# A change to a kernel

A Trainium2 kernel in raw Bass. Each change is traced through the code before it is run; then its result is given, and at the end why.

## The inputs

From the reference program:

~~~python
kernel_name = 'mk_hybrid_d4_jaxref_r8_c849c6'
~~~

The reference program's inputs, by name, type and shape:

~~~text
L0_attn_a_x: float32 [2, 1024, 128]
L0_attn_a_Wq: float32 [128, 128]
L0_attn_a_bq: float32 [128]
L0_attn_a_Wk: float32 [128, 128]
L0_attn_a_bk: float32 [128]
L0_attn_a_Wv: float32 [128, 128]
L0_attn_a_bv: float32 [128]
L0_attn_a_Wo: float32 [128, 128]
L0_attn_a_bo: float32 [128]
L0_attn_b_Wq: float32 [128, 128]
L0_attn_b_Wk: float32 [128, 32]
L0_attn_b_Wv: float32 [128, 32]
L0_attn_b_Wo: float32 [128, 128]
L0_ffn_w1: float32 [128, 512]
L0_ffn_b1: float32 [512]
L0_ffn_w2: float32 [512, 128]
L0_ffn_b2: float32 [128]
L1_attn_a_ln1_w: float32 [128]
L1_attn_a_ln1_b: float32 [128]
L1_attn_a_conv_w: float32 [128, 1, 4]
L1_attn_a_conv_b: float32 [128]
L1_attn_a_qk_w: float32 [128, 128]
L1_attn_a_v_w: float32 [128, 128]
L1_attn_a_g_w: float32 [128, 128]
L1_attn_a_g_b: float32 [128]
L1_attn_a_o_w: float32 [128, 128]
L1_attn_a_onorm_w: float32 [128]
L1_attn_a_onorm_b: float32 [128]
L1_attn_a_gamma_attn: float32 [16, 1, 1]
L1_attn_a_ln2_w: float32 [128]
L1_attn_a_ln2_b: float32 [128]
L1_attn_a_gate_w: float32 [512, 128]
L1_attn_a_up_w: float32 [512, 128]
L1_attn_a_down_w: float32 [128, 512]
L1_attn_a_gamma1: float32 [128]
L1_attn_a_gamma2: float32 [128]
L1_attn_b_Wq: float32 [128, 128]
L1_attn_b_bq: float32 [128]
L1_attn_b_Wk: float32 [128, 128]
L1_attn_b_bk: float32 [128]
L1_attn_b_Wv: float32 [128, 128]
L1_attn_b_bv: float32 [128]
L1_attn_b_Wo: float32 [128, 128]
L1_attn_b_bo: float32 [128]
L1_ffn_wqkv: float32 [2, 128, 1536]
L1_ffn_q_scale: float32 [2, 64]
L1_ffn_k_scale: float32 [2, 64]
L1_ffn_wo: float32 [2, 512, 128]
L1_ffn_ln_g: float32 [2, 128]
L1_ffn_ln_b: float32 [2, 128]
L1_ffn_w1: float32 [2, 128, 682]
L1_ffn_b1: float32 [2, 682]
L1_ffn_w2: float32 [2, 341, 128]
L1_ffn_b2: float32 [2, 128]
L2_attn_a_Wq: float32 [128, 128]
L2_attn_a_bq: float32 [128]
L2_attn_a_Wk: float32 [128, 128]
L2_attn_a_bk: float32 [128]
L2_attn_a_Wv: float32 [128, 128]
L2_attn_a_bv: float32 [128]
L2_attn_a_Wo: float32 [128, 128]
L2_attn_a_bo: float32 [128]
L2_attn_b_ln_g: float32 [128]
L2_attn_b_ln_b: float32 [128]
L2_attn_b_sq_w: float32 [128, 128]
L2_attn_b_sq_b: float32 [128]
L2_attn_b_srw_w: float32 [128, 128]
L2_attn_b_srw_b: float32 [128]
L2_attn_b_res_scale: float32 [1]
L2_attn_b_in_proj_w: float32 [128, 512]
L2_attn_b_conv_w: float32 [256, 4]
L2_attn_b_conv_b: float32 [256]
L2_attn_b_x_proj_w: float32 [256, 40]
L2_attn_b_dt_w: float32 [8, 256]
L2_attn_b_dt_b: float32 [256]
L2_attn_b_A_log: float32 [256, 16]
L2_attn_b_D: float32 [256]
L2_attn_b_out_proj_w: float32 [256, 128]
L2_ffn_W_fc: float32 [512, 128]
L2_ffn_ln_w: float32 [512]
L2_ffn_ln_b: float32 [512]
L2_ffn_W_proj: float32 [128, 512]
L3_attn_a_Wq: float32 [8, 128, 128]
L3_attn_a_bq: float32 [8, 128]
L3_attn_a_Wk: float32 [8, 128, 128]
L3_attn_a_bk: float32 [8, 128]
L3_attn_a_Wv: float32 [8, 128, 128]
L3_attn_a_bv: float32 [8, 128]
L3_attn_a_Wo: float32 [8, 128, 128]
L3_attn_a_bo: float32 [8, 128]
L3_attn_a_g1: float32 [8, 128]
L3_attn_a_be1: float32 [8, 128]
L3_attn_a_g2: float32 [8, 128]
L3_attn_a_be2: float32 [8, 128]
L3_attn_a_W1: float32 [8, 128, 512]
L3_attn_a_c1: float32 [8, 512]
L3_attn_a_W2: float32 [8, 512, 128]
L3_attn_a_c2: float32 [8, 128]
L3_attn_a_gf: float32 [128]
L3_attn_a_bef: float32 [128]
L3_attn_b_theta_log: float32 [64]
L3_attn_b_nu_log: float32 [64]
L3_attn_b_gamma_log: float32 [64]
L3_attn_b_B_re: float32 [64, 128]
L3_attn_b_B_im: float32 [64, 128]
L3_attn_b_C_re: float32 [128, 64]
L3_attn_b_C_im: float32 [128, 64]
L3_attn_b_D: float32 [128]
L3_ffn_ln1_scale: float32 [128]
L3_ffn_ln1_shift: float32 [128]
L3_ffn_wq: float32 [128, 128]
L3_ffn_wk: float32 [128, 128]
L3_ffn_wv: float32 [128, 128]
L3_ffn_wo: float32 [128, 128]
L3_ffn_bo: float32 [128]
L3_ffn_ln2_scale: float32 [128]
L3_ffn_ln2_shift: float32 [128]
L3_ffn_gate_w: float32 [128, 8]
L3_ffn_w1: float32 [8, 128, 256]
L3_ffn_w2: float32 [8, 128, 256]
L3_ffn_w3: float32 [8, 256, 128]
~~~

## The kernel

This version passes the check below. Parts that the changes do not touch are left out, as marked.

~~~python
import numpy as np
import concourse.bass as bass
from concourse import mybir
from contextlib import ExitStack
F32 = mybir.dt.float32
BF16 = mybir.dt.bfloat16
I32 = mybir.dt.int32
ACT = mybir.ActivationFunctionType
ALU = mybir.AluOpType
AX = mybir.AxisListType
PLAN = ["L0a", "L0f", "L0b", "L0f", "L1a", "L1f0", "L1f1", "L1b", "L1f0", "L1f1", "L2a", "L2f", "L2m", "L2f",
        "L3a0", "L3a1", "L3a2", "L3a3", "L3a4", "L3a5", "L3a6", "L3a7", "L3f", "L3l", "L3f"]
# ... lines 13 to 18 left out
def const_arrays():
# ... lines 20 to 27 left out
    return [("C", eye - np.float32(1 / 128)), ("AVG", np.full((128, 128), 1 / 128, np.float32)),
            ("ONE", np.ones((128, 128), np.float32)), ("I", eye), ("BLK8", blk(8)), ("BLK8C", blkc(8)), ("BLK64C", blkc(64)),
# ... lines 30 to 35 left out
def half_arrays():
# ... lines 37 to 43 left out
    return [("I", np.eye(128)), ("LOWQ", np.where(k <= i, 0, NEG)), ("LOWK", np.where(i <= k, 0, NEG)),
# ... lines 45 to 183 left out
def places(plan):
    at, where = 0, {}
    for sec in ["CST"] + plan:
# ... lines 187 to 189 left out
        for n, c, _ in layout(sec, None):
# ... lines 191 to 204 left out
    def on(self, key):
        return (None, 0) if COUNTING[0] else self.at[key]
# ... lines 207 to 210 left out
class Flags:
    def __init__(self, nc, ctx):
        self.nc, self.ctx, self.all, self.lines, self.engine = nc, ctx, {}, {}, None
# ... lines 214 to 217 left out
    def line_of(self, name):
        called = name if name in LINES else name.split("_")[0] + "_" + self.engine
# ... lines 220 to 233 left out
    def wait_ge(self, sem, value):
        if self.seen.get(id(sem), 0) < value:
            self.seen[id(sem)] = value
            self.e.wait_ge(sem, value)
def deal(places, items):
    return {item: places[n % len(places)] for n, item in enumerate(items)}
def drain(steps):
    for _ in steps:
# ... lines 242 to 248 left out
    wide = lambda p: (min(512, 128 * (p[1] + 1) - p[3]) if causal else 512) + 90
# ... lines 250 to 305 left out
def program(nc, plan, wall, half, pad, xin, out):
    where, _ = places(plan)
    ctx = ExitStack()
    with ctx:
        def sb(name, n):
            return ctx.enter_context(nc.sbuf_tensor(name, [128, n], F32))
# ... lines 312 to 316 left out
        H16 = ctx.enter_context(nc.sbuf_tensor("H16", [128, 1320], BF16))
# ... lines 318 to 324 left out
        PS = ctx.enter_context(nc.psum_tensor("PS", [128, 4096], F32))
        F = Flags(nc, ctx)
# ... lines 327 to 330 left out
        free = {}
        order = {causal: attention_order(causal) for causal in (False, True)}
        units_of = {causal: attention_units(causal) for causal in (False, True)}
        def bank(k, n=512):
            return PS[:, 512 * k:512 * k + n]
# ... lines 336 to 342 left out
        H = {"I": H16[:, 0:128], "LOWQ": H16[:, 128:256], "LOWK": H16[:, 256:384], "BAND": H16[:, 384:512], "BAND0": H16[:, 512:640],
             "EXP8": H16[0:48, 640:768], "EXP64": H16[0:24, 768:1280], "J8": H16[0:24, 1280:1288], "J32": H16[0:96, 1288:1320]}
# ... lines 345 to 363 left out
        def ln_pe(e, w, k, src, ready, chunks, A, B, sq=(0, 1, 2, 3), gap=0):
            for c in chunks:
# ... lines 366 to 368 left out
                for i in range(4):
                    if len(chunks) == 4:
                        t = mm(e, bank(A[c])[:, ts_(i)], (src[:, ts_(4 * c + i)], C("C")))
                    else:
                        t = e.transpose(bank(A[c])[:, ts_(i)], src[:, ts_(4 * c + i)], C("I"))
                t.then_inc(*F.ln_turned.up((k, c)))
                free[A[c]] = F.ln_normal.on((k, c))
            for _ in range(2 + gap):
                yield
            for c in chunks:
                w.wait_ge(*F.ln_normal.on((k, c)))
                w.wait_ge(*free[B[c]])
                for i in range(4):
                    t = e.transpose(bank(B[c])[:, ts_(i)], slot_of(sq[c])[:, ts_(i)], C("I"))
# ... lines 383 to 389 left out
        def ln_act(e, w, k, dst, chunks, A, B, g=None, b=None, sq=(0, 1, 2, 3), gap=0):
# ... lines 391 to 394 left out
            for _ in range(2 + gap):
# ... lines 396 to 403 left out
        def ln_dve(e, w, k, chunks, A, sq=(0, 1, 2, 3), gap=0):
# ... lines 405 to 419 left out
            for c in chunks:
                sums, mean, _ = ln_stats(c)
# ... lines 422 to 430 left out
            for c in chunks:
                _, mean, rstd = ln_stats(c)
# ... lines 433 to 436 left out
            for _ in range(2 + gap):
                yield
        def ln_pool(e, w, k, chunks, gap=0):
            share = 1.0 / 128.0 if len(chunks) == 4 else 1.0
            for c in chunks:
                _, mean, rstd = ln_stats(c)
# ... lines 443 to 446 left out
            for _ in range(3 + gap):
# ... lines 448 to 458 left out
        def twin_pe(e, w, s):
# ... lines 460 to 465 left out
            for inner in (1, 0):
                for c in ALL:
# ... lines 468 to 470 left out
                    for i in range(4):
                        t = e.transpose(twin_bank(c, inner)[:, ts_(i)], twin_slot(c, inner)[:, ts_(i)], C("I"))
# ... lines 473 to 541 left out
        def turned(e, p, f, n=16):
            for i in range(4):
                t = mm(e, p[0:3 * n, ts_(i)], (thirds(f, n)[:, i, :], H["I"]))
# ... lines 545 to 588 left out
        def la_pe(e, w, k, n, ready, W, chunks, banks, own, ones, added):
            pairs, bs, at = la_places(k, chunks, banks)
            _, _, _, _, num, rows = la_slots(chunks, own)
# ... lines 592 to 639 left out
            for c in chunks:
                b = at["turn", c]
                w.wait_ge(*F.la_rows.on((k, c)))
                mm(e, bank(b), (H["EXP8"], turned_rows(slot_of(rows[c])))).then_inc(*F.la_wide.up((k, c)))
# ... lines 644 to 656 left out
        def la_act(e, w, k, W, chunks, banks, own):
# ... lines 658 to 687 left out
            for _ in range(4):
# ... lines 689 to 810 left out
        def narrow_dve(e, w, k, c, banks, add):
            for _ in range(4):
# ... lines 813 to 896 left out
        def attention_pe(e, w, s, V, vhead, causal, wo, added):
            units = units_of[causal]
            for kind, n, *args in order[causal]:
                if kind == "max":
# ... lines 901 to 914 left out
                    if diag:
                        for g in range(2):
                            e.matmul(bank(ring(n + g))[:, m - 128:m], H["I"], H["LOWQ"], start=False, stop=True).then_inc(
# ... lines 918 to 920 left out
                if kind == "rows":
# ... lines 922 to 925 left out
                    for q2 in range(2):
                        for r2 in range(2):
                            l = MBT[:, 512 * ((i // 2) % 2) + 256 * q2 + 128 * r2:512 * ((i // 2) % 2) + 256 * q2 + 128 * r2 + 67]
                            t = mm(e, p[0:67, 256 * r2 + 128 * q2:256 * r2 + 128 * q2 + 128], (l, H["I"]))
                    t.then_inc(*F.at_max_turned.up((s, k, i)))
                    free[ring(n)] = F.at_max_rows.on((s, k, i))
                if kind == "front":
# ... lines 933 to 936 left out
                    sv = PS[:, 512 * ks:512 * ks + 1024].rearrange("p (j t) -> p j t", j=2)
# ... lines 938 to 944 left out
                    if diag:
                        for g in range(2):
                            t = e.matmul(sv[:, g, off:off + 128], H["I"], H["LOWK"], start=False, stop=True)
# ... lines 948 to 968 left out
                if kind == "finish":
# ... lines 970 to 973 left out
                    for i in range(4):
                        t = e.transpose(bank(p)[:, ts_(i)], slot(qc)[:, ts_(i)], C("I"))
                    t.then_inc(*F.at_sums_turned.up((s, k, qc)))
                    free[p] = F.at_divided.on((s, k, qc))
                if kind == "turn":
# ... lines 979 to 981 left out
                    for i in range(4):
                        t = e.transpose(bank(p)[:, ts_(i)], ATT[:, 4 * c + i, :], C("I"))
# ... lines 984 to 991 left out
        def attention_act(e, w, s, scale, causal):
            units = units_of[causal]
            for kind, n, *args in order[causal]:
# ... lines 995 to 1000 left out
                if kind == "front":
# ... lines 1002 to 1005 left out
                    sv = PS[:, 512 * ks:512 * ks + 1024].rearrange("p (j t) -> p j t", j=2)
# ... lines 1007 to 1099 left out
        ROPE = [("wq", "wqs", "cq", "sq", QP), ("wk", "wks", "ck", "sk", KP)]
# ... lines 1101 to 1121 left out
        def l0b_dve(e, w, s, W):
            w.wait_ge(*x_ready(s - 1, 3))
            e.memset(V4, 1.0).then_inc(*F.v_ones.up(s))
            for j in range(9):
                if j < 8:
                    c, side = divmod(j, 2)
                    _, _, tc, tsn, _ = ROPE[side]
# ... lines 1129 to 1243 left out
        def l1a_pe(e, w, s, W):
# ... lines 1245 to 1269 left out
            for c in ALL:
                w.wait_ge(*F.conv_rows.on((s, c)))
                mm(e, bank(c), (H["EXP8"], turned_rows(slot(4 + c)))).then_inc(*F.conv_wide.up((s, c)))
# ... lines 1273 to 1308 left out
        def l1a_dve(e, w, s, W):
# ... lines 1310 to 1338 left out
            first = slice(0, 1024)
            w.wait_ge(*F.conv_gate.on((s, 1)))
            w.wait_ge(*F.conv_v_copied.on((s, 1)))
            e.tensor_tensor(s1[:, first], v[:, first], g[:, first], ALU.mult).then_inc(*F.dve_step.up())
            w.wait_ge(*F.dve_step.newest())
            e.tensor_tensor(s1[:, first], s1[:, first], dec, ALU.mult).then_inc(*F.conv_decayed.up((s, 0)))
# ... lines 1345 to 1383 left out
                    for b in range(2):
                        w.wait_ge(*F.conv_rdecay.on(s))
                        w.wait_ge(*F.conv_k_unit.on((s, 2 * b + 1)))
                        e.tensor_tensor(h[:, 1024 * b:1024 * b + 1024], rdec, KPAD[:, b, 1:1025], ALU.mult).then_inc(*F.conv_scaled.up((s, b)))
                drain(ln_pool(e, w, (s, k), ALL))
            for c in ALL:
                w.wait_ge(*F.conv_x2.on((s, c)))
                e.tensor_tensor(X[:, cs(c)], X[:, cs(c)], x1[:, cs(c)], ALU.add).then_inc(*x_done[c].up(s))
        QH = big(2, 2).rearrange("p (r z t) -> p r z t", r=4, z=2)
        KH = big(4, 2).rearrange("p (r z t) -> p r z t", r=4, z=2)
        VH = big(6, 2).rearrange("p (t n) -> p t n", t=8)
        KB = big(8)[:, 0:256].rearrange("p (r t) -> p r t", r=4)
        VX = VXT[:, :].rearrange("p (t n) -> p t n", t=4)
        GH = [AR[:, 17152 + 512 * m:17664 + 512 * m] for m in range(3)]
        PW = [AR[:, 18688 + 256 * i:18944 + 256 * i].rearrange("p (g t) -> p g t", g=2) for i in range(4)]
        PTR = [AR[:, 19712 + 256 * i:19968 + 256 * i].rearrange("p (g t) -> p g t", g=2) for i in range(3)]
        PARTS = [AR[:, 22528 + 512 * i:23040 + 512 * i] for i in range(2)]
        OB = AR[:, 23552:25600].rearrange("p (r t) -> p r t", r=4)
        RN = SM[:, 128:256]
        NM = [SM[:, 8 + 8 * i:14 + 8 * i] for i in range(8)]
        PROJ = [("q", "sq", "sqs", "tqc", "tqs", QH), ("k", "sk", "sks", "tkc", "tks", KH)]
        ITEMS = [(r, z) for z in (1, 0) for r in range(4)]
        SLOTS = range(-16, 142)
        UNITS = 128
        def ln_slot(q):
            return 16 * q + 30 if q < 7 else 134
        def gate_slot(q):
            return 16 * q + 39 if q < 6 else (133, 138)[q - 6]
        def down_slot(q):
            return gate_slot(q) + (2 if q == 6 else 1)
        def l1f_dense(slot_):
            g, n = slot_ // 16 + 1, slot_ % 16
            first, second = [], []
            if 3 <= g and slot_ - 3 in [ln_slot(q) for q in range(8)]:
                first += [("back", q, 0) for q in range(8) if ln_slot(q) + 3 == slot_]
            if g < 8:
                for j, at in enumerate((0, 1, 2, 3, 5, 6, 9, 10)):
                    if n == at:
                        first += [("a", g, j)]
                second = [("norm", g, j) for j, at in enumerate((2, 3, 4, 4, 6, 7, 10, 11)) if n == at] + second
                if n == 11:
                    first += [("turn", g, 0)]
                wide = 12 if g else 13
                if n in (wide, wide + 1):
                    first += [("wide", g, 2 * (n - wide))]
                    second += [("wide", g, 2 * (n - wide) + 1)]
                second += [("v", g, j) for j, at in enumerate((8, 11, 14, 15) if g else (8, 11, 12, 12)) if n == at]
            for q in range(8):
                if slot_ == 16 * q + 20:
                    first += [("wo", q, 0)]
                if slot_ == ln_slot(q):
                    second += [("ln", q, 0)]
                if slot_ == gate_slot(q):
                    first += [("gate", q, 0), ("up", q, 0), ("gate", q, 1)]
                    second += [("up", q, 1), ("gate", q, 2), ("up", q, 2)]
                if slot_ == down_slot(q):
                    first += [("down", q, 0)]
            return first, second
        def l1f_banks():
            items = [x for u in SLOTS for part in l1f_dense(u) for x in part if x[0] not in ("norm", "ln", "back")]
            return deal((5, 6, 7), items)
        def unit(u):
            g, n = u // 16, u % 16
            return g, n // 4, n % 4
        def shift_act(e, w, k, src, ready, c):
            w.wait_ge(*ready)
            copy(e, big(1)[0:64, cs(c)], src[0:64, cs(c)]).then_inc(*F.half_copied.up(k))
        def shift_dve(e, w, k, src, ready, c):
            h, first = big(1), 512 * c + (1 if c % 2 == 0 else 0)
            w.wait_ge(*ready)
            if c % 2 == 0:
                e.memset(h[64:128, 512 * c:512 * c + 1], 0.0)
            e.tensor_copy(h[64:128, first:512 * c + 512], src[64:128, first - 1:512 * c + 511]).then_inc(*F.half_shifted.up(k))
        def score_at(u):
            return bank(u % 2, 256).rearrange("p (g t) -> p g t", g=2)
        TURNED = bank(2, 256).rearrange("p (g t) -> p g t", g=2)
        def l1f_weights(s):
            views = [weights(s), weights(s + 1)]
            return lambda g: views[g // 4]
        def l1f_pe(e, w, s, W0):
# ... lines 1464 to 1469 stand in the diff
                    c, Wg = g % 4, W(g)
                    if x in at:
                        k = at[x]
                        if name == "a" and j == 0:
                            w.wait_ge(*F.half_copied.on((s, 0, g)))
                            w.wait_ge(*F.half_shifted.on((s, 0, g)))
                        if name == "turn":
                            w.wait_ge(*F.head_parts.on((s, g)))
                        if name == "wide":
                            w.wait_ge(*F.head_rows.on((s, g)))
                        if name == "wo":
                            w.wait_ge(*F.win_o.on((s, g, 3)))
                        if name == "gate":
# ... lines 1483 to 1488 stand in the diff
                        mm(e, bank(k), (Wg(PROJ[z][0])[:, ts_(r)], h[:, cs(c)])).then_inc(*F.head_mm.up((s, g, j)))
                        free[k] = F.head_cos.on((s, g, j))
                    if name == "norm":
                        r, z = ITEMS[j]
                        w.wait_ge(*F.head_squared.on((s, g, j)))
                        if j % 4 == 0:
                            w.wait_ge(*free[4])
                        for i in range(4):
                            n = 32 * z + 8 * i + 2 * r
                            t = mm(e, bank(4)[:, n:n + 2], (slot(j % 4)[:, ts_(i)], C("BLK64C")))
                        t.then_inc(*F.head_norm.up((s, g, j)))
                        free[4] = F.head_norm_max.on((s, g, z))
                    if name == "v":
                        mm(e, bank(k), (h[:, ts_(4 * c + j)], Wg("v"))).then_inc(*F.head_v.up((s, g, j)))
                        free[k] = F.head_v_copied.on((s, g, j))
                    if name == "turn":
                        turned(e, bank(k), PARTS[g % 2], 8).then_inc(*F.head_turned.up((s, g)))
                        free[k] = F.head_rows.on((s, g))
                    if name == "wide":
                        mm(e, bank(k), (H["EXP64"][:, ts_(j)], turned_rows(PARTS[g % 2], 8))).then_inc(*F.head_wide.up((s, g, j)))
                        free[k] = F.head_k.on((s, g, j))
                    if name == "wo":
                        mm(e, bank(k), *[(Wg("wo")[:, ts_(r)], OB[:, r, :]) for r in range(4)]).then_inc(*F.win_wo.up((s, g)))
                        free[k] = F.win_x1.on((s, g))
                    if name == "ln":
                        next(norm[g])
                    if name == "back":
                        drain(norm[g])
                    if name == "gate":
                        mm(e, bank(k), (Wg("w1")[:, 384 + 128 * j:512 + 128 * j], h[:, cs(c)])).then_inc(*F.geglu_gate.up((s, g, j)))
                        free[k] = F.geglu_bent.on((s, g, j))
                    if name == "up":
                        mm(e, bank(k), (Wg("w1")[:, ts_(j)], h[:, cs(c)])).then_inc(*F.geglu_up.up((s, g, j)))
                        free[k] = F.geglu_h.on((s, g, j))
                    if name == "down":
                        mm(e, bank(k), *[(Wg("w2")[:, ts_(m)], GH[m]) for m in range(3)]).then_inc(*F.geglu_down.up((s, g)))
                        free[k] = F.geglu_x.on((s + g // 4, c))
            def scores(u, g):
                c, r, i = unit(u)
                z, sv, top, P = c % 2, score_at(u), c % 2 == 0 and i == 0, slice(64 * g, 64 * g + 64)
                q, k = QH[P, r, z, ts_(i)], KH[P, r, z, :]
                if g == 0:
                    e.matmul(bank(u % 2, 256), H["I"], H["BAND0" if top else "BAND"].unsqueeze(1).to_broadcast([128, 2, 128]), start=True, stop=False)
                e.matmul(sv[0:64, g, 0:64], q[:, 0:64], k[:, 128 * i:128 * i + 64], start=False, stop=(g == 1 and top))
                if not top:
                    e.matmul(sv[0:64, g, 64:128], q[:, 0:64], k[:, 128 * i - 64:128 * i] if i else KB[P, r, :], start=False, stop=(g == 1))
                return e.matmul(sv[64:128, g, :], q[:, 64:128], k[:, ts_(i)], start=False, stop=(g == 1))
            def values(u):
                c, r, i = unit(u)
                tb, tile, rows = PTR[u % 3], 4 * (c % 2) + i, slice(0, 64 if c % 2 == 0 and i == 0 else 128)
                for g in range(2):
                    d, o = slice(128 * r + 64 * g, 128 * r + 64 * g + 64), bank(3)[64 * g:64 * g + 64, ts_(i)]
                    e.matmul(o[:, 64:128], VH[:, tile, d], tb[:, g, 64:128], start=True, stop=True)
                    t = e.matmul(o[:, 0:64], VX[rows, i, d], tb[rows, g, 0:64], start=True, stop=True)
                return t
            def fill(n):
                w.wait_ge(*free[0])
                for _ in range(n):
                    e.matmul(bank(0), H["I"], H16[:, 0:512], start=True, stop=True)
            for u in SLOTS:
                first, second = l1f_dense(u)
                if u == 48:
                    begin(w, s + 1)
                if 0 <= u < UNITS:
                    g, r, i = unit(u)
                    if i == 0 and r == 0:
                        w.wait_ge(*F.head_k.on((s, g, 3)))
                        w.wait_ge(*F.head_sum.on((s, g, 7)))
                    if i == 0 and g % 2:
                        w.wait_ge(*F.head_tail.on((s, g)))
                    w.wait_ge(*(free[u] if u < 2 else F.win_exp.on((s, u - 2))))
                    scores(u, 0).then_inc(*F.win_score_one.up((s, u)))
                if 0 <= u - 4 < UNITS:
                    g, r, i = unit(u - 4)
                    w.wait_ge(*F.win_pt.on((s, u - 4)))
                    if i == 0:
                        w.wait_ge(*F.head_v_copied.on((s, g, 3)))
                        w.wait_ge(*free[3])
                    w.wait_ge(*F.win_vx.on((s, g, i)))
                    values(u - 4).then_inc(*F.win_pv.up((s, u - 4)))
                if 0 <= u < UNITS:
                    w.wait_ge(*F.win_score_one.on((s, u)))
                    scores(u, 1).then_inc(*F.win_score.up((s, u)))
                if 0 <= u - 4 < UNITS:
                    g, r, i = unit(u - 4)
# ... lines 1574 to 1579 stand in the diff
                    w.wait_ge(*(F.win_pt.on((s, u - 3)) if u >= 3 else free[2]))
                    for g in range(2):
                        t = e.transpose(TURNED[:, g, :], pw[:, g, :], C("I"))
                    t.then_inc(*F.win_turned.up((s, u - 2)))
                if u == -2:
                    fill(12)
                dense(second)
                if u == -1:
                    fill(8)
            free[0], free[1] = F.win_exp.on((s, UNITS - 2)), F.win_exp.on((s, UNITS - 1))
            free[2] = F.win_pt.on((s, UNITS - 1))
        def l1f_act(e, w, s, W0):
            h, x1, at, W = big(1), big(10), l1f_banks(), l1f_weights(s)
            norm = {q: ln_act(e, w, (s, q), h, [q % 4], {q % 4: 4}, {q % 4: 4}, W(q)("lg"), W(q)("lb"), {q % 4: 12 + (q + 1) % 2}) for q in range(8)}
            for c in ALL:
                shift_act(e, w, (s, 0, c), big(0), F.ln_out.on((s, c)), c)
            for u in SLOTS:
                first, second = l1f_dense(u)
                if u == 48:
                    begin(w, s + 1)
                if 0 <= u < UNITS:
                    g, r, i = unit(u)
                    nm, pw, sv = NM[u % 8], PW[u % 4], score_at(u)
                    rq = RN[:, 64 * (g % 2) + 8 * i + 2 * r:64 * (g % 2) + 8 * i + 2 * r + 2]
                    w.wait_ge(*F.win_bias.on((s, u)))
                    if u >= 4:
                        w.wait_ge(*F.win_turned.on((s, u - 4)))
                    for z in range(2):
                        t = e.activation(pw[:, z, :], sv[:, z, :], ACT.Exp, bias=nm[:, 2 + z:3 + z], scale=rq[:, z:z + 1], accum_out=nm[:, 4 + z:5 + z])
                    t.then_inc(*F.win_exp.up((s, u)))
                if 0 <= u - 4 < UNITS and u % 4 == 3:
                    g, r, i = unit(u - 4)
                    w.wait_ge(*F.win_pv.on((s, u - 4)))
                    if r == 0 and g:
                        w.wait_ge(*F.win_wo.on((s, g - 1)))
                    copy(e, OB[:, r, :], bank(3)).then_inc(*F.win_o.up((s, g, r)))
                for x in first + second:
                    name, g, j = x
                    if name == "a":
                        if 8 * g + j >= 4:
                            w.wait_ge(*F.head_norm.on((s, g, j - 4) if j >= 4 else (s, g - 1, j + 4)))
                        w.wait_ge(*F.head_mm.on((s, g, j)))
                        if 8 * g + j >= 2:
                            w.wait_ge(*swap_in[(j - 2) % 4].on((s, g, j - 2) if j >= 2 else (s, g - 1, j + 6)))
                        copy(e, RAW[j % 2], bank(at[x])).then_inc(*F.head_raw.up((s, g, j)))
                        e.activation(slot(j % 4), bank(at[x]), ACT.Square).then_inc(*F.head_squared.up((s, g, j)))
                    if name == "v":
                        w.wait_ge(*F.head_v.on((s, g, j)))
                        if g >= 2 and j == 3:
                            w.wait_ge(*F.win_vx.on((s, g - 1, 0)))
                        copy(e, VH[:, 4 * (g % 2) + j, :], bank(at[x])).then_inc(*F.head_v_copied.up((s, g, j)))
                    if name == "turn":
                        w.wait_ge(*F.head_turned.on((s, g)))
                        copy(e, turned_rows(PARTS[g % 2], 8), bank(at[x])[0:24, :]).then_inc(*F.head_rows.up((s, g)))
                    if name == "back":
                        drain(norm[g])
                    if name == "gate":
                        w.wait_ge(*F.geglu_gate.on((s, g, j)))
                        if g:
                            w.wait_ge(*F.geglu_down.on((s, g - 1)))
                        e.activation(GH[j], bank(at[x]), ACT.Gelu, bias=W(g)("b1")[:, 3 + j:4 + j]).then_inc(*F.geglu_bent.up((s, g, j)))
                for q in range(8):
                    if u == 16 * q + 21:
                        shift_act(e, w, (s, 1, q), x1, F.win_x1.on((s, q)), q % 4)
                    if u == down_slot(q) + 1 and q < 4:
                        shift_act(e, w, (s, 0, q + 4), big(0), F.geglu_x.on((s, q)), q)
        def l1f_dve(e, w, s, W0):
            x, h, x1, at, W = big(0), big(1), big(10), l1f_banks(), l1f_weights(s)
            norm = {q: ln_dve(e, w, (s, q), [q % 4], {q % 4: 4}, {q % 4: 12 + (q + 1) % 2}) for q in range(8)}
            roots = {}
            for c in ALL:
                shift_dve(e, w, (s, 0, c), x, F.ln_out.on((s, c)), c)
            def gated(items):
                for name, g, j in items:
                    if name == "up":
                        w.wait_ge(*F.geglu_up.on((s, g, j)))
                        w.wait_ge(*F.geglu_bent.on((s, g, j)))
                        stt(e, GH[j], bank(at[name, g, j]), W(g)("b1")[:, j:j + 1], GH[j], ALU.add, ALU.mult).then_inc(*F.geglu_h.up((s, g, j)))
            for u in SLOTS:
                if u == 48:
                    begin(w, s + 1)
                if 0 <= u < UNITS:
                    g, r, i = unit(u)
                    nm, rq = NM[u % 8], RN[:, 64 * (g % 2) + 8 * i + 2 * r:64 * (g % 2) + 8 * i + 2 * r + 2]
# ... lines 1664 to 1672 left out
                first, second = l1f_dense(u - 1) if u > -16 else ([], [])
                for item in first + second:
                    name, g, j = item
                    c = g % 4
                    if name == "a":
                        r, z = ITEMS[j]
                        _, scale, _, table, _, dst = PROJ[z]
# ... lines 1680 to 1706 left out
                for name, g, j in l1f_dense(u - 2)[0] if u > -15 else []:
                    if name == "a":
                        _, _, scale, _, table, _ = PROJ[ITEMS[j][1]]
                        w.wait_ge(*swap_in[j % 4].on((s, g, j)))
                        stt(e, slot(4 + j % 4), slot(4 + j % 4), W(g)(scale), W(g)(table)[:, cs(g % 2)], ALU.mult, ALU.mult).then_inc(*F.head_sin.up((s, g, j)))
                first, second = l1f_dense(u)
                gated(first)
                if 0 <= u - 2 < UNITS:
# ... lines 1715 to 1717 left out
                    e.tensor_copy(PTR[(u - 2) % 3], TURNED).then_inc(*F.win_pt.up((s, u - 2)))
# ... lines 1719 to 1739 left out
        def l1f_pool(e, w, s, W0):
            for u in SLOTS:
# ... lines 1742 to 1745 left out
                first, second = l1f_dense(u - 1) if u > -16 else ([], [])
# ... lines 1747 to 1784 left out
        def l2a_pe(e, w, s, W):
# ... lines 1786 to 1799 left out
            for u in range(len(ROWS) + 2):
                if u < len(ROWS):
                    b, i = ROWS[u]
                    ks, wide = 2 * (u % 2), 128 * (i + 1)
                    sc = PS[:, 512 * ks:512 * ks + 1024]
# ... lines 1805 to 1810 left out
                    e.matmul(sc[:, wide - 128:wide], H["I"], H["LOWQ"], start=False, stop=True).then_inc(*F.one_score.up((s, u)))
                    free[ks] = free[ks + 1] = F.one_exp.on((s, u))
                if 1 <= u <= len(ROWS):
# ... lines 1814 to 1817 left out
                    for z in range(i + 1):
                        t = e.transpose(PS[:, 2048 + 128 * z:2176 + 128 * z], PROB[(u - 1) % 3][:, ts_(z)], C("I"))
# ... lines 1820 to 1829 left out
        def l2a_act(e, w, s, W):
# ... lines 1831 to 1839 left out
            for u in range(len(ROWS) + 2):
                if u < len(ROWS):
# ... lines 1842 to 1846 left out
                    e.activation(PROB[u % 3][:, 0:wide], PS[:, 512 * ks:512 * ks + wide], ACT.Exp, bias=SM[:, 60 + u:61 + u], scale=sc,
                                 accum_out=SM[:, 80 + u:81 + u]).then_inc(*F.one_exp.up((s, u)))
                if 1 <= u <= len(ROWS):
# ... lines 1850 to 1853 left out
                    copy(e, PROBT[(u - 1) % 2][:, 0:wide], PS[:, 2048:2048 + wide]).then_inc(*F.one_pt.up((s, u - 1)))
# ... lines 1855 to 1858 left out
        def l2a_dve(e, w, s, W):
            sc = float(np.float32(128.0) ** np.float32(-0.5))
            for u, (b, i) in enumerate(ROWS):
# ... lines 1862 to 1864 left out
                e.tensor_reduce(nm, PS[:, 512 * ks:512 * ks + wide], AX.X, ALU.max, negate=True).then_inc(*F.dve_step.up())
# ... lines 1866 to 1888 left out
        def l2f_pe(e, w, s, W):
# ... lines 1890 to 1896 left out
            for c, step in l2f_skew():
# ... lines 1898 to 1919 left out
                if step == 3:
                    w.wait_ge(*F.wide_rstd.on((s, c)))
                    w.wait_ge(*free[k])
                    for i in range(4):
                        t = mm(e, bank(k)[:, ts_(i)], (SV[:, 16 + 4 * c + i:17 + 4 * c + i].to_broadcast([128, 128]), C("I")))
# ... lines 1925 to 2012 left out
        DA = PS[:, 2048:3072]
# ... lines 2014 to 2016 left out
        PB_, PC_ = PS[:, 0:1024], PS[:, 1024:2048]
        MY = PS[:, 3072:4096]
        STEPS = [(b, d, j) for b in range(2) for d in range(2) for j in range(16)]
        def l2m_pe(e, w, s, W):
# ... lines 2021 to 2054 left out
            for k in range(-2, len(STEPS) + 1):
                if 0 <= k < len(STEPS):
# ... lines 2057 to 2059 left out
                    for o in range(2):
                        t = mm(e, PC_[:, cs(o)], (H["J32"][:, 16 + j:17 + j].to_broadcast([96, 128]), BC[0:96, 1024 * b + 512 * o:1024 * b + 512 * o + 512]))
                    t.then_inc(*F.ssm_c.up((s, k)))
                    free[2] = free[3] = F.ssm_hc.on((s, k))
                if k + 2 < len(STEPS):
# ... lines 2065 to 2067 left out
                    for o in range(2):
                        t = mm(e, PB_[:, cs(o)], (H["J32"][:, j:j + 1].to_broadcast([96, 128]), BC[0:96, 1024 * b + 512 * o:1024 * b + 512 * o + 512]))
                    t.then_inc(*F.ssm_b.up((s, k + 2)))
                    free[0] = free[1] = F.ssm_b_copied.on((s, k + 2))
                if k >= 1:
# ... lines 2073 to 2077 left out
                    for o in range(2):
                        t = e.matmul(MY[:, cs(o)], C("I"), DB[(k - 1) % 4][:, cs(o)], start=(j == 0), stop=(j == 15))
# ... lines 2080 to 2292 left out
        def layers_pool(e, w, s0, c):
            yield from ln_pool(e, w, (s0, "in"), [c])
            for l in range(8):
                for _ in range(9):
                    yield
                yield from ln_pool(e, w, (s0 + l, "a"), [c], 2)
                for _ in range(5):
# ... lines 2300 to 2336 left out
        def l3f_pe(e, w, s, W):
# ... lines 2338 to 2346 left out
            for kind, *at in MOE_STEPS:
# ... lines 2348 to 2360 left out
                if kind == "turn":
                    c = at[0]
                    w.wait_ge(*F.moe_weight_parts.on(s))
                    for i in range(4):
                        t = mm(e, bank(k)[0:24, ts_(i)], (WP[:, 4 * c + i, :], H["I"]))
                    t.then_inc(*F.moe_weight_turned.up((s, c)))
                    free[k] = F.moe_weight_rows.on((s, c))
                if kind == "weight":
# ... lines 2369 to 2371 left out
                    mm(e, bank(k), (H["J8"][:, x:x + 1].to_broadcast([24, 128]), WT[0:24, cs(c)])).then_inc(*F.moe_weight.up((s, u)))
# ... lines 2373 to 2562 left out
        def load(e, s):
            b0, nb, _ = where[plan[s]]
# ... lines 2565 to 2571 left out
        def sp_main(e):
            w, F.engine = Waits(e), "sp"
            b0, nb, _ = where["CST"]
            e.dma_start(CS[:, :], wall[:, b0:b0 + nb]).then_inc(*F.consts_in.up("full", 16))
            e.dma_start(H16[:, :], half[:, :]).then_inc(*F.consts_in.up("half", 16))
# ... lines 2577 to 2656 left out
        def _(e):
            sp_main(e)
        @block.tensor
        def _(e):
            pe_main(e)
        @block.scalar
        def _(e):
            act_main(e)
        @block.vector
        def _(e):
            dve_main(e)
        @block.gpsimd
        def _(e):
            pool_main(e)
def kernel(**inputs):
# ... lines 2672 to 2676 left out
    for sec, (begin, _, names) in where.items():
# ... lines 2678 to 2682 left out
    half = np.concatenate([a for _, a in consts], 1).astype(ml_dtypes.bfloat16)
# ... lines 2684 to 2694 left out
~~~

## The check

Each version is built for the chip and then run in the instruction-level simulator with its race detector on. The run must end, and the outputs must be finite and agree with the reference within bounds. A version can fail by a data race, a semaphore race, a deadlock, NaN or inf, wrong values, a read of memory that it has not written, or a refusal by the build. The simulator fills memory that was never written with NaN and refuses most reads of bytes that still belong to an earlier tile. The race detector takes semaphore waits and drains, with what follows from them, as order. Queue order serves between TensorE's matmuls and transposes, except in the row-tile case below; on another engine it does not order a compute instruction's write after an earlier compute instruction's read, whatever the distance. It also counts as data races, when nothing orders them, two engines on one PSUM bank and 32-partition quadrant, reads included; two matmuls from different row tiles of one tiling mode into one bank and quadrant; and two Pool instructions in which different Q7 cores both read or both write the same 16 partitions, the cores being counted from each operand's start partition. A wait on an engine's compute instruction covers its earlier compute instructions. Most reads of SBUF or PSUM bytes last written under another tensor's name are refused, padding included.

## Change 1, to the kernel above

~~~diff
--- before.py
+++ after.py
@@ -1464,6 +1464,9 @@
             h, at, W = big(1), l1f_banks(), l1f_weights(s)
             shifted = lambda q: lambda c: [F.half_copied.on((s, 1, q)), F.half_shifted.on((s, 1, q))]
             norm = {q: ln_pe(e, w, (s, q), h, shifted(q), [q % 4], {q % 4: 4}, {q % 4: 4}, {q % 4: 12 + (q + 1) % 2}) for q in range(8)}
+            def keep(n):
+                for _ in range(n):
+                    e.matmul(PS[:, 1280:1536], H["I"], H16[:, 0:256], start=True, stop=True)
             def dense(items):
                 for x in items:
                     name, g, j = x
@@ -1483,6 +1486,8 @@
                             w.wait_ge(*F.ln_out.on(((s, g), c)))
                         if name == "down":
                             w.wait_ge(*F.geglu_h.on((s, g, 2)))
+                        if name == "wide" and j == 3:
+                            keep(8)
                         w.wait_ge(*free[k])
                     if name == "a":
                         r, z = ITEMS[j]
@@ -1574,6 +1579,8 @@
                     if i == 3:
                         free[3] = F.win_o.on((s, g, r))
                 dense(first)
+                if (0 <= u < 112 and not first) or 124 <= u < 128:
+                    keep(4)
                 if 0 <= u - 2 < UNITS:
                     pw = PW[(u - 2) % 4]
                     w.wait_ge(*F.win_p.on((s, u - 2)))
~~~

### Trace

1. Hunks in order.
   - Hunk 1 adds `keep(n)`: n matmuls with stationary `H["I"]` and moving `H16[:, 0:256]` into `PS[:, 1280:1536]`, with no semaphore.
   - Hunk 2 calls `keep(8)` in `dense`, for `wide` with j == 3, before `w.wait_ge(*free[k])`.
   - Hunk 3 calls `keep(4)` after `dense(first)`, when `(0 <= u < 112 and not first) or 124 <= u < 128`. This is ahead of the `win_p` and `win_pt` waits.

2. Which bank is it? `bank(k)` starts at 512*k, so bank 2 is columns 1024 to 1535. Columns 1280:1536 are its upper half. `TURNED = bank(2, 256)` is columns 1024 to 1279, the lower half. The bytes are disjoint, but the bank and all four quadrants are shared.

3. Are the operands legal? Both are bf16 in SBUF with 128 partitions. The output is 256 fp32 columns inside one bank. `H16` has 1320 columns and is loaded as a constant; `fill` already reads its columns 0:512. Legality closes here.

4. Does `start=True` hurt TURNED's data? It clears written-bits of the bank and leaves the data alone. Each transpose in TURNED is complete in itself and nothing accumulates there. Values survive on that account.

5. Who else touches bank 2 in this section? TensorE transposes into it: `t = e.transpose(TURNED[:, g, :], pw[:, g, :], C("I"))`, raising `win_turned` for u-2. VectorE then reads it: `e.tensor_copy(PTR[(u - 2) % 3], TURNED).then_inc(*F.win_pt.up((s, u - 2)))`. `l1f_banks` deals only 5, 6 and 7, so the dense work stays out.

6. Where does `keep(8)` fall? For g ≥ 1, `wide` is 12, and second holds j = 2*(n-12)+1, so j = 3 comes at n = 13. Middle trip u = 29 (g = 2):
   - The transposes write TURNED for item 27 and raise `win_turned` 27.
   - `dense(second)` runs next. Its norm list has no 13 and its v list has no 13, so its only item is ("wide", 2, 3).
   - The wait there is `head_rows` for g = 2, raised by ScalarE after its copy of the turned rows. The same wait was already met for j = 0 at u = 28.
   - The eight matmuls into bank 2 follow.

   VectorE may copy item 27 as soon as `win_turned` 27 is up. Does TensorE wait for `win_pt` 27 before `keep(8)`? No; the printed wait on it comes at u = 30, in front of the next transposes. Nothing orders the copy against the fillers.

7. Could the copy be held until after `keep(8)`? The fillers raise no semaphore. Lines 1715 to 1717 in front of the copy are left out, and its natural wait there is `win_turned`. The following `wide` matmul does raise `head_wide`, but no printed line connects the copy to it.

8. Where does `keep(4)` fall? `a` takes n = 0, 1, 2, 3, 5, 6, 9 and 10, `turn` takes 11, and `wide` takes 12 and 13. First is empty at u = 4, 7, 8, 14 and 15, among others. At u = 4, slot 3 transposed item 1. Slot 4 waits on `win_exp` 2, `win_pt` 0, `win_vx`, and TensorE's own `win_score_one` 4. The wait on `win_pt` 1 stands below `keep(4)`.

9. Does `win_exp` 2 imply the copy of item 1? ScalarE's exp 2 waits for `win_bias` 2, which VectorE raises for slot u = 2. The copy of item 1 is issued by VectorE in its slot 3. A wait covers only earlier instructions, so that copy is not covered. The maker of `win_vx` is in left-out lines; it does not affect step 6, where no such wait stands between the transposes and the fillers.

10. Other ends. At u = 124 to 127 first is empty and `keep(4)` again precedes `win_pt` u-3. At u = -2 (g = 0, n = 14) `keep(8)` runs before any wait on `free[2]` in this section; whether the earlier owner is finished is not shown.

11. Does disjoint data excuse it? The Trainium skill's PSUM page says a TensorE write and a VectorE read on one bank and quadrant collide even at disjoint columns, and asks for a guard by bank and quadrant. The check counts that as a data race.

12. Could it hang? `keep` adds no wait and no increment, so no semaphore count changes. No cycle arises.

13. Weighing. The fault is the unordered pair of `keep` writes and the VectorE read of TURNED, both in bank 2. It recurs in most groups. No deadlock, count or operand fault competes with it. The forecast is a data race by PSUM bank conflict.

Verdict before the run: it fails with a data race (chance of passing: 4 in 100).

### Result

The version failed with a data race.

~~~text
PsumBankConflict: PSUM bank conflict (core 0): PE WRITE(PS) and the earlier DVE READ(PS) both use PSUM bank 2, partitions 0-31, and nothing orders them: the earlier instruction is DVE instruction #925 and engine PE is only synchronized with DVE instructions through #917.
Prior Instruction I-33270 : DVE TensorCopy wait:S[win_pe]>=10 out=[dt.float32@AR_set+19968:[[25600, 128], [1, 256]]] in=[dt.float32@PS_set+1024:[[4096, 128], [1, 256]]]  update:S[win_dve]++1
Current Instruction I-5337 :  PE Matmult out=[dt.float32@PS_set+1280:[[4096, 128], [1, 256]]] in=[dt.bfloat16@H16_set:[[1320, 128], [1, 256]], dt.bfloat16@H16_set:[[1320, 128], [1, 128]]] start_tensor_calc=True stop_tensor_calc=True tile_size=(128, 128) tile_position=(0, 0) 
~~~

## Trying a fix

Steps 8 and 9 found it: DVE #925 reads `TURNED` into offset 19968, `PTR[1]`, likely item 1; PE, synchronized only through #917, writes column 1280 of bank 2. `keep(4)` must follow the `win_pt` wait; `keep(8)`, step 6, needs the bank that `free[k]` grants.

~~~diff
--- before.py
+++ after.py
@@ -1465,7 +1465,7 @@
             shifted = lambda q: lambda c: [F.half_copied.on((s, 1, q)), F.half_shifted.on((s, 1, q))]
             norm = {q: ln_pe(e, w, (s, q), h, shifted(q), [q % 4], {q % 4: 4}, {q % 4: 4}, {q % 4: 12 + (q + 1) % 2}) for q in range(8)}
-            def keep(n):
+            def keep(n, o):
                 for _ in range(n):
-                    e.matmul(PS[:, 1280:1536], H["I"], H16[:, 0:256], start=True, stop=True)
+                    e.matmul(o, H["I"], H16[:, 0:256], start=True, stop=True)
             def dense(items):
                 for x in items:
@@ -1487,7 +1487,7 @@
                         if name == "down":
                             w.wait_ge(*F.geglu_h.on((s, g, 2)))
+                        w.wait_ge(*free[k])
                         if name == "wide" and j == 3:
-                            keep(8)
-                        w.wait_ge(*free[k])
+                            keep(8, bank(k, 256))
                     if name == "a":
                         r, z = ITEMS[j]
@@ -1580,10 +1580,10 @@
                         free[3] = F.win_o.on((s, g, r))
                 dense(first)
-                if (0 <= u < 112 and not first) or 124 <= u < 128:
-                    keep(4)
                 if 0 <= u - 2 < UNITS:
                     pw = PW[(u - 2) % 4]
+                    w.wait_ge(*(F.win_pt.on((s, u - 3)) if u >= 3 else free[2]))
+                    if u < 112 and not first or 124 <= u < 128:
+                        keep(4, PS[:, 1280:1536])
                     w.wait_ge(*F.win_p.on((s, u - 2)))
-                    w.wait_ge(*(F.win_pt.on((s, u - 3)) if u >= 3 else free[2]))
                     for g in range(2):
                         t = e.transpose(TURNED[:, g, :], pw[:, g, :], C("I"))
~~~

Each `keep(4)` now follows the copy of item u-3 and precedes the transposes whose `win_turned` releases the next copy. No slot loses it, since `first` is filled at u = 0 and 1. `keep(8)` enters a bank already released, and the `wide` matmul overwrites it. No wait or count is added. The remaining risk is a full-array write followed by a 24-row matmul in one bank; `scores` already follows `BAND` with 64-row matmuls. Chance of passing: 91 in 100.

The patched version passed the check.

The run confirms both moves together under the check; it tested neither alone, and the patched version was not run on a chip. The patch cures the fault: all fillers stay, and no new wait is added. They give up filling TensorE's time in the waits on `win_pt` and, for `keep(8)`, on `free[k]`. That the `wide` matmul overwrites the fillers' values rests on `mm`, whose lines are left out. No other printed place needs mending.

## Why change 1 failed

The check's rule by bank and quadrant decides the case, and the Trainium skill's PSUM page states it too: disjoint columns do not help. Before the change, the transposes were this section's only printed TensorE writes to bank 2, and the wait on `win_pt` u-3 stood directly ahead of them.

A chip would be exposed too: the page measures `PSUM_COLLISION` and wrong reads for this pair, disjoint columns included, when the accesses overlap.

The trace in hindsight. The forecast was right. Step 8 decided it: at u = 4 the wait on `win_pt` 1 stands below `keep(4)`, and the message's `PTR[1]` copy fits that slot. Step 6 found the same hazard for `keep(8)` at u = 29; it holds by the code but is likely not the reported pair, since the first `keep(8)` after a copy comes at u = 13, following item 11, which goes to `PTR[2]`.

Step 9 left open what raises `win_vx`, in left-out lines; the result settles that neither `win_bias` nor `win_vx` ordered the copy. Step 8's list of the waits in slot 4 leaves out two printed ones, on `head_v_copied` for j = 3 of group 0 and on `free[3]`; by the result, neither ordered the copy. Step 7 rested on an unseen wait, which the message shows as `win_pe` >= 10. Step 10's doubt about bank 2 at u = -2 is not settled by this message; the patched version puts those fillers in the bank that `free[k]` grants.

To carry over. When filler matmuls are added to an unused half of a PSUM bank, find the last VectorE or ScalarE access of that whole bank and quadrant, and check that TensorE's wait for it comes before the filler, not merely before the next useful write. Check the other side too: the next VectorE or ScalarE access of that bank and quadrant must be ordered after the last filler, for example by a wait, its own or one passed on through another engine, on a TensorE matmul or transpose that is not issued before the last filler.
